# A change to a kernel

A Trainium2 kernel in Tile for eight cores. Each change is traced through the code before it is run; then its result is given, and at the end why.

## The inputs

From the reference program:

~~~python
kernel_name = 'mk_adaln_d2_jaxref_r4_a226e6'
~~~

The reference program's inputs, by name, type and shape, before any split over the cores:

~~~text
L0_attn_x: bfloat16 [8, 1024, 256]
L0_attn_W_query: bfloat16 [256, 256]
L0_attn_W_key: bfloat16 [256, 256]
L0_attn_W_value: bfloat16 [256, 256]
L0_attn_W_proj: bfloat16 [256, 256]
L0_attn_b_proj: bfloat16 [256]
L0_ffn_W_r: bfloat16 [256, 256]
L0_ffn_W_k: bfloat16 [256, 256]
L0_ffn_W_v: bfloat16 [256, 256]
L0_ffn_mu_r: bfloat16 [256]
L0_ffn_mu_k: bfloat16 [256]
L0_c: bfloat16 [8, 256]
L0_wmod: bfloat16 [256, 1536]
L1_attn_Wq: bfloat16 [256, 256]
L1_attn_Wk: bfloat16 [256, 256]
L1_attn_Wv: bfloat16 [256, 256]
L1_attn_Wo: bfloat16 [256, 256]
L1_ffn_W: bfloat16 [256, 256]
L1_ffn_b: bfloat16 [256]
L1_ffn_lora_down: bfloat16 [4, 100]
L1_ffn_lora_up: bfloat16 [50, 4]
L1_ffn_down_aux: bfloat16 [100, 256]
L1_ffn_up_aux: bfloat16 [256, 50]
L1_c: bfloat16 [8, 256]
L1_wmod: bfloat16 [256, 1536]
~~~

## The kernel

This version passes the check below.

~~~python
import contextlib
import numpy as np
import ml_dtypes
import concourse.bass as bass
from concourse import mybir
F32 = mybir.dt.float32
BF16 = mybir.dt.bfloat16
ALU = mybir.AluOpType
ACTF = mybir.ActivationFunctionType
ET = mybir.EngineType
CORES = ("core_a", "core_b", "hbm")
T = 1024
D = 256
CH = 256
NCH = T // CH
LAG = 2
WARM = (12, 2, 2, 1)
SUM_MIN, SUM_MAX = 1e-25, 1e25
def input_shard_spec():
    return {
        "L0_attn_x": (CORES, None, None),
        "L0_c": (CORES, None),
        "L1_c": (CORES, None),
    }
def _bf(a):
    return np.asarray(a, np.float32).astype(ml_dtypes.bfloat16)
def _constants():
    p = np.arange(128)
    sub = p % 32
    loc = np.arange(CH)
    hi, lo = (loc // 32) * 32, loc % 32
    pos_q = np.zeros((128, CH), np.float32)
    pos_k = np.zeros((128, CH), np.float32)
    for a, v in ((20, -hi), (21, -lo), (22, -hi), (23, -lo)):
        pos_q[sub == a] = v
    for a, v in ((16, hi), (17, lo), (18, hi), (19, lo)):
        pos_k[sub == a] = v
    pos_k[(sub == 24) | (sub == 25)] = 1.0
    slopes = (2.0 ** (-8.0 * np.arange(1, 17, dtype=np.float32) / 16)).astype(np.float32)
    s_hi = _bf(slopes).astype(np.float32)
    s_lo = _bf(slopes - s_hi).astype(np.float32)
    add = np.zeros((128, 2, 4, NCH), np.float32)
    for oe in range(4):
        o, e = divmod(oe, 2)
        for r in range(4):
            h = 8 * o + 2 * r + e
            for c in range(NCH):
                b = 32 * r
                add[b + 16 : b + 18, 0, oe, c] = s_hi[h]
                add[b + 18 : b + 20, 0, oe, c] = s_lo[h]
                add[[b + 20, b + 22], 0, oe, c] = -CH * c
                add[[b + 16, b + 18], 1, oe, c] = CH * c
                add[b + 20 : b + 22, 1, oe, c] = s_hi[h]
                add[b + 22 : b + 24, 1, oe, c] = s_lo[h]
    cf = np.zeros((128, 56), np.float32)
    cf[:, 48] = (sub == 24) | (sub == 25)
    cf[:, 49] = 1.0
    cf[16 * np.arange(8), 40 + np.arange(8)] = 1.0
    cf[:, 0:32] = add.reshape(128, 32)
    cf[:, 32] = (sub < 16)
    cf[:, 33] = (sub >= 16)
    cf[:, 34:38] = -0.5
    cb = np.zeros((128, 128 + 128 + 2 * CH + 64 + 128), np.float32)
    cb[:, 0:128] = np.eye(128)
    cb[0, 128:256] = 1.0
    cb[32, 128:256] = 1.0
    cb[:, 256 : 256 + CH] = pos_q
    cb[:, 256 + CH : 256 + 2 * CH] = pos_k
    cb[:, 256 + 2 * CH : 256 + 2 * CH + 16] = 1.0
    cb[:, 256 + 2 * CH + 48 : 256 + 2 * CH + 64] = 1.0
    cb[:, -128:] = np.where(np.arange(128)[None, :] > np.arange(128)[:, None], -1e30, 0.0)
    inv = 1.0 / 10000.0 ** (np.arange(0, 16, 2, dtype=np.float32) / 16)
    ang = np.arange(T, dtype=np.float32)[None, :] * inv[p % 8][:, None].astype(np.float32)
    trig = np.stack([np.cos(ang), np.sin(ang)], axis=1)
    return cf.astype(np.float32), _bf(cb), _bf(trig)
def _units(l):
    per = CH // 128
    units = [(c, 0, per) for c in range(NCH)]
    return units if l == 0 else units[:-1] + [(NCH - 1, b, 1) for b in range(per)]
def _bins(unit):
    c, b0, nb = unit
    bins, cur, used = [], [], 0
    first = c * (CH // 128) + b0
    for kb in list(range(first, first + nb)) + list(range(first)):
        q0 = max(0, 128 * (kb - first))
        w = 128 * nb - q0
        if used + w > 512:
            bins.append((cur, used))
            cur, used = [], 0
        cur.append((kb, used, q0, w, kb >= first))
        used += w
    bins.append((cur, used))
    return bins
class _Fillers:
    def __init__(self):
        self.items, self.done, self.ready, self.credit, self.now = [], set(), set(), 0.0, 0
    def add(self, label, g, pieces, deadline, after=(), attention=None, free=False, at=0):
        it = dict(key=(deadline, len(self.items)), label=label, g=g, left=pieces, after=after, attention=attention, at=at, free=free)
        self.items.append(it)
        self.items.sort(key=lambda x: x["key"])
    def runnable(self, free):
        return [
            it for it in self.items
            if it["free"] == free and it["at"] <= self.now and all(a in self.done for a in it["after"])
            and (it["attention"] is None or it["attention"] in self.ready)
        ]
    def advance(self, it):
        free = it["free"]
        try:
            n = next(it["g"]) or 0
        except StopIteration:
            self.items.remove(it)
            self.done.add(it["label"])
            return False
        it["at"], it["free"] = self.now + abs(n), n < 0
        if not free:
            it["left"] -= 1
        return not free
    def slot(self, now, second):
        self.now = now
        if not second:
            rate, sofar = 0.0, 0
            for it in self.items:
                sofar += max(it["left"], 1)
                rate = max(rate, sofar / max(it["key"][0] - now, 1))
            self.credit = min(self.credit + rate, 3.0)
        while any([self.advance(it) or True for it in self.runnable(True)]):
            pass
        if self.credit >= 1.0 and self.pump():
            self.credit -= 1.0
            return True
        return False
    def pump(self, limit=None):
        while True:
            for it in self.runnable(True):
                self.advance(it)
            run = [it for it in self.runnable(False) if limit is None or it["key"] <= limit]
            if not run:
                return False
            if self.advance(run[0]):
                return True
    def flush(self, label):
        now = self.now
        while any(it["label"] == label or label is None for it in self.items):
            if not self.pump(next((it["key"] for it in self.items if it["label"] == label), None)):
                self.now += 0.5
        self.now = now
class _Kernel:
    def __init__(self, tc, ins, out, tables, safe):
        self.tc, self.nc, self.ins, self.out, self.tables, self.safe = tc, tc.nc, ins, out, tables, safe
    def misc(self, shape, dt=F32):
        if not self.startup and not self.spare:
            return self.ps_misc.tile(shape, dt, name="misc")
        t = self.ps_s.tile([128, 2, 512], F32, name="st")[:, 0, :]
        t = t if dt == F32 else t.bitcast(dt)
        if len(shape) == 3:
            t = t[:, 0 : shape[1] * shape[2]].rearrange("p (a b) -> p a b", a=shape[1])
        elif len(shape) == 4:
            t = t[:, 0 : shape[1] * shape[2] * shape[3]].rearrange("p (a b c) -> p a b c", a=shape[1], b=shape[2])
        return t
    def load_consts(self):
        nc, sb, ins = self.nc, self.const, self.ins
        cf, cb, trig = self.tables
        self.x_in = []
        x = ins["L0_attn_x"]
        for c in range(NCH):
            t = sb.tile([128, CH // 128, D], BF16, name=f"xin{c}")
            self.x_in.append(t)
        xv = x[0, :, :].rearrange("(c b p) d -> c p b d", p=128, b=CH // 128)
        nc.sync.dma_start(out=self.x_in[0][:], in_=xv[0])
        self.cf = sb.tile([128, 56], F32, name="cf")
        nc.sync.dma_start(out=self.cf[:], in_=cf[:, :])
        self.cb = sb.tile([128, cb.shape[1]], BF16, name="cb")
        self.cvec = []
        for l in range(2):
            t = sb.tile([128, 2], BF16, name=f"cvec{l}")
            nc.scalar.dma_start(out=t[:], in_=ins[f"L{l}_c"][0, :].rearrange("(k p) -> p k", p=128))
            self.cvec.append(t)
            if l == 0:
                nc.scalar.dma_start(out=self.cb[:], in_=cb[:, :])
                nc.scalar.activation(self.primed[:], self.zeros[:, 0:2], ACTF.Tanh)
        self.wmod = []
        for l in range(2):
            self.wmod.append(sb.tile([128, 2, 6 * D], BF16, name=f"wmod{l}"))
        wv = [ins[f"L{l}_wmod"][:, :].rearrange("(k p) n -> p k n", p=128) for l in range(2)]
        nc.sync.dma_start(out=self.wmod[0][:, :, 0:512], in_=wv[0][:, :, 0:512])
        self.ident = self.cb[:, 0:128]
        self.sel = self.cb[:, 128:256]
        self.pos = [self.cb[:, 256 : 256 + CH], self.cb[:, 256 + CH : 256 + 2 * CH]]
        self.ones = [self.cb[:, 256 + 2 * CH + 32 * e : 256 + 2 * CH + 32 * e + 32] for e in range(2)]
        self.w = {}
        def load(eng, name, k=2):
            t = sb.tile([128, k, D], BF16, name="w_" + name)
            eng.dma_start(out=t[:], in_=ins[name][:, :].rearrange("(k p) n -> p k n", p=128))
            self.w[name] = t
        load(nc.sync, "L0_attn_W_query")
        load(nc.scalar, "L0_attn_W_key")
        nc.sync.dma_start(out=self.x_in[1][:], in_=xv[1])
        load(nc.scalar, "L0_attn_W_value")
        nc.scalar.dma_start(out=self.x_in[2][:], in_=xv[2])
        nc.sync.dma_start(out=self.x_in[3][:], in_=xv[3])
        nc.sync.dma_start(out=self.wmod[0][:, :, 512:], in_=wv[0][:, :, 512:])
        load(nc.sync, "L0_attn_W_proj")
        for n in ("L0_ffn_W_r", "L0_ffn_W_k", "L0_ffn_W_v"):
            load(nc.sync, n)
        self.mu = sb.tile([128, 2, 2], BF16, name="mu")
        for i, n in enumerate(("L0_ffn_mu_r", "L0_ffn_mu_k")):
            nc.sync.dma_start(out=self.mu[:, i, :], in_=ins[n][:].rearrange("(k p) -> p k", p=128))
        self.bias_in = sb.tile([1, 2, D], BF16, name="bias_in")
        nc.sync.dma_start(out=self.bias_in[0:1, 0, :], in_=ins["L0_attn_b_proj"][:].rearrange("(o n) -> o n", o=1))
        nc.sync.dma_start(out=self.bias_in[0:1, 1, :], in_=ins["L1_ffn_b"][:].rearrange("(o n) -> o n", o=1))
        nc.sync.dma_start(out=self.wmod[1][:], in_=wv[1])
        for n in ("L1_attn_Wq", "L1_attn_Wk", "L1_attn_Wv", "L1_attn_Wo", "L1_ffn_W"):
            load(nc.sync, n)
        self.trig = sb.tile([128, 2, T], BF16, name="trig")
        nc.sync.dma_start(out=self.trig[:], in_=trig[:, :, :])
        self.ldnT = sb.tile([100, 4], BF16, name="ldnT")
        nc.sync.dma_start(out=self.ldnT[:], in_=ins["L1_ffn_lora_down"][:, :].rearrange("r k -> k r"))
        self.lup = sb.tile([50, 4], BF16, name="lup")
        nc.sync.dma_start(out=self.lup[:], in_=ins["L1_ffn_lora_up"][:, :])
        self.dna = sb.tile([100, D], BF16, name="dna")
        nc.sync.dma_start(out=self.dna[:], in_=ins["L1_ffn_down_aux"][:, :])
        self.upa = sb.tile([128, 2, 50], BF16, name="upa")
        nc.sync.dma_start(out=self.upa[:], in_=ins["L1_ffn_up_aux"][:, :].rearrange("(k p) n -> p k n", p=128))
        self.V = [[sb.tile([128, CH // 128, 384], BF16, name=f"V{l}{c}") for c in range(NCH)] for l in range(2)]
        self.wpad = [sb.tile([128, 2, 4, 4, 32], BF16, name=f"wpad{i}") for i in range(2)]
        nc.vector.memset(self.wpad[0][:], 0.0)
        nc.vector.memset(self.wpad[1][:], 0.0)
        self.brow = [sb.tile([128, D], BF16, name=f"brow{l}") for l in range(2)]
        self.headselb = sb.tile([128, 8], BF16, name="headselb")
        if not self.safe:
            self.good = sb.tile([128, 2 * CH // 128 * 8], F32, name="good")
        self.pad_values(0, 0)
        self.half = self.cf[:, 34:38]
        self.maxrow = self.cf[:, 48:49]
        self.maskb = self.cb[:, cb.shape[1] - 128 :]
    def pad_values(self, l, c):
        self.nc.gpsimd.memset(self.V[l][c][:].rearrange("p b (m x) -> p (b m) x", x=48)[:, :, 16:32], 0.0)
    def late_consts(self):
        nc = self.nc
        for c in range(1, NCH):
            self.pad_values(0, c)
        for l in range(2):
            nc.gpsimd.memset(self.brow[l][:], 0.0)
        nc.gpsimd.tensor_copy(self.headselb[:], self.cf[:, 40:48])
        if not self.safe:
            nc.gpsimd.memset(self.good[:], 1.0)
        for c in range(NCH):
            self.pad_values(1, c)
    def silu(self, l):
        nc, sb = self.nc, self.const
        th = sb.tile([128, 2], F32, name=f"mth{l}")
        nc.scalar.activation(th[:], self.cvec[l][:], ACTF.Tanh, scale=0.5)
        sf = sb.tile([128, 2], F32, name=f"sf_{l}")
        nc.vector.scalar_tensor_tensor(sf[:], th[:], 1.0, self.cvec[l][:], ALU.add, ALU.mult)
        s2 = sb.tile([128, 2], BF16, name=f"s2_{l}")
        nc.vector.tensor_copy(s2[:], sf[:])
        self.s2f[l] = sf
        self.s2[l] = s2
        self.modc[l] = sb.tile([128, 8], F32, name=f"modc{l}")
    def modulation(self, l, part):
        nc, sb = self.nc, self.const
        s2, wm = self.s2[l], self.wmod[l]
        ps = self.misc([128, 2, CH])
        todo = [x for j, x in enumerate(((0, 0), (1, 2), (3, 4), (4, 6))) if (j >= 2) == (part == 1)]
        for src, dst in todo:
            for k in range(2):
                for kk in range(2):
                    nc.tensor.matmul(
                        ps[:, 0, dst + k : dst + k + 1], wm[:, kk, src * D + k * 128 : src * D + k * 128 + 128],
                        s2[:, kk : kk + 1], start=kk == 0, stop=kk == 1,
                    )
        for src, dst in todo:
            one = 1.0 if src in (1, 4) else 0.0
            nc.vector.tensor_scalar(self.modc[l][:, dst : dst + 2], ps[:, 0, dst : dst + 2], 0.5, one, ALU.mult, ALU.add)
        if part == 0:
            return
        yield
        s2b = self.wk.tile([128, 3, 2, 128], BF16, name="s2b", bufs=1)
        rest = self.s2f[l]
        for i in range(3):
            nc.gpsimd.tensor_copy(s2b[:, i], rest[:].unsqueeze(2).to_broadcast([128, 2, 128]))
            if i < 2:
                nxt = sb.tile([128, 2], F32, name=f"s2r{l}{i}")
                nc.gpsimd.tensor_tensor(nxt[:], rest[:], s2b[:, i, :, 0], ALU.subtract)
                rest = nxt
        ps = self.misc([128, 2, D])
        for g, src in enumerate((2, 5)):
            for i in range(3):
                for kk in range(2):
                    nc.tensor.matmul(ps[:, g, :], s2b[:, i, kk, :], wm[:, kk, src * D : src * D + D], start=i + kk == 0, stop=i + kk == 3)
        a = self.wk.tile([128, 2, D], F32, name="gate_a", bufs=1)
        s = self.wk.tile([128, 2, D], F32, name="gate_s", bufs=1)
        self.gate[l] = sb.tile([128, 2, D], F32, name=f"gate{l}")
        nc.vector.tensor_scalar(s[:], ps[:], 0.0, 2.0, ALU.is_ge, ALU.mult)
        nc.vector.scalar_tensor_tensor(a[:], s[:], -1.0, ps[:], ALU.add, ALU.mult)
        nc.vector.tensor_scalar(a[:], a[:], 0.5, 0.25, ALU.mult, ALU.max)
        nc.vector.scalar_tensor_tensor(self.gate[l][:], s[:], -1.0, a[:], ALU.add, ALU.mult)
        g = self.gate[l][0:1, l, :]
        t = self.wk.tile([1, D], F32, name="brow_t", bufs=1)
        nc.gpsimd.tensor_tensor(t[:], self.bias_in[0:1, l, :], g, ALU.mult)
        nc.gpsimd.tensor_copy(self.brow[l][0:1, :], t[:])
        nc.gpsimd.tensor_tensor(self.brow[l][32:33, :], t[:], self.brow[l][0:1, :], ALU.subtract)
    def mu_columns(self):
        nc, sb = self.nc, self.const
        self.omu = sb.tile([128, 2, 2], F32, name="omu")
        self.muf = sb.tile([128, 2, 2], F32, name="muf")
        nc.vector.tensor_scalar(self.omu[:], self.mu[:], -1.0, 1.0, ALU.mult, ALU.add)
        nc.vector.tensor_copy(self.muf[:], self.mu[:])
    def prep_wpad(self, i):
        n = ("L0_attn_W_query", "L0_attn_W_key")[i]
        for e in range(2):
            src = self.w[n][:].rearrange("p k (o r e d) -> p (k o) r e d", o=2, r=4, e=2, d=16)[:, :, :, e, :]
            dst = self.wpad[i][:].rearrange("p k (o e) r x -> p (k o) e r x", o=2, e=2)[:, :, e, :, 0:16]
            self.nc.vector.tensor_copy(dst, src)
    def transposed(self, name):
        ps = self.misc([128, 2, D], BF16)
        w = self.w[name]
        for k in range(2):
            for o in range(2):
                self.nc.tensor.transpose(ps[:, k, o * 128 : o * 128 + 128], w[:, o, k * 128 : k * 128 + 128], self.ident)
        return ps
    def prep_ffn0(self):
        nc, sb = self.nc, self.const
        wp = sb.tile([128, 2, D], BF16, name="wproj0")
        nc.gpsimd.tensor_tensor(wp[:], self.w["L0_attn_W_proj"][:], self.gate[0][:, 0:1, :].to_broadcast([128, 2, D]), ALU.mult)
        self.wproj[0] = wp
        yield
        muf, omu = self.muf, self.omu
        self.wshift = []
        for i, n in enumerate(("L0_ffn_W_r", "L0_ffn_W_k")):
            ps = self.transposed(n)
            wt = sb.tile([128, 2, 2, D], BF16, name=f"wshift{i}")
            tw = self.wk.tile([128, 2, D], BF16, name="tw", bufs=1)
            nc.vector.tensor_copy(tw[:], ps[:])
            for k in range(2):
                nc.vector.tensor_scalar(wt[:, 0, k, :], tw[:, k, :], muf[:, i, k : k + 1], None, ALU.mult)
                nc.vector.tensor_scalar(wt[:, 1, k, :], tw[:, k, :], omu[:, i, k : k + 1], None, ALU.mult)
            self.wshift.append(wt)
            yield
        ps = self.transposed("L0_ffn_W_v")
        wt = sb.tile([128, 2, D], BF16, name="wvT")
        g = self.gate[0][:, 1:2, :].to_broadcast([128, 2, D])
        nc.vector.scalar_tensor_tensor(wt[:], ps[:], 0.5, g, ALU.mult, ALU.mult)
        self.wvT = wt
        yield
    def prep_l1(self):
        nc, sb = self.nc, self.const
        self.w1 = {}
        for n in ("L1_attn_Wq", "L1_attn_Wk"):
            ps = self.transposed(n)
            wt = sb.tile([128, 2, D], BF16, name="t_" + n)
            wr = sb.tile([128, 2, D], BF16, name="r_" + n)
            nc.vector.tensor_copy(wt[:], ps[:])
            pv = wt[:].rearrange("p k (h s d) -> p (k h) s d", s=2, d=8)
            rv = wr[:].rearrange("p k (h s d) -> p (k h) s d", s=2, d=8)
            nc.vector.tensor_scalar(rv[:, :, 0, :], pv[:, :, 1, :], -1.0, None, ALU.mult)
            nc.vector.tensor_copy(rv[:, :, 1, :], pv[:, :, 0, :])
            self.w1[n] = (wt, wr)
            if self.safe:
                pads = []
                for j, t in enumerate((wt, wr)):
                    p = sb.tile([128, 2, 4, 4, 32], BF16, name=f"pad_{n}{j}")
                    nc.gpsimd.memset(p[:], 0.0)
                    for e in range(2):
                        src = t[:].rearrange("p k (o r e d) -> p (k o) r e d", o=2, r=4, e=2, d=16)[:, :, :, e, :]
                        nc.vector.tensor_copy(p[:].rearrange("p k (o e) r x -> p (k o) e r x", o=2, e=2)[:, :, e, :, 0:16], src)
                    pads.append(p)
                self.w1[n] = pads
            yield
        ps = self.transposed("L1_attn_Wv")
        wt = sb.tile([128, 2, D], BF16, name="t_wv1")
        nc.vector.tensor_copy(wt[:], ps[:])
        self.w1["v"] = wt
        yield
        yield from self.modulation(1, 0) or ()
        yield
        yield from self.modulation(1, 1)
        yield 1.5
        ps = self.transposed("L1_attn_Wo")
        wt = sb.tile([128, 2, D], BF16, name="t_wo1")
        nc.vector.tensor_tensor(wt[:], ps[:], self.gate[1][:, 0:1, :].to_broadcast([128, 2, D]), ALU.mult)
        self.wproj[1] = wt
        yield
        ps = self.misc([128, 512])
        nc.tensor.matmul(ps[0:4, 0:D], self.ldnT[:], self.dna[:], start=True, stop=True)
        a = sb.tile([4, D], BF16, name="lora_a")
        nc.vector.tensor_copy(a[:], ps[0:4, 0:D])
        yield
        ps = self.misc([128, 1024], BF16)
        for k in range(2):
            nc.tensor.transpose(ps[0:50, k * 128 : k * 128 + 128], self.upa[:, k, :], self.ident)
        upT = sb.tile([50, D], BF16, name="upT")
        nc.vector.tensor_copy(upT[:], ps[0:50, 0:D])
        yield 1
        ps = self.misc([128, 512])
        nc.tensor.matmul(ps[0:4, 0:D], self.lup[:], upT[:], start=True, stop=True)
        bt = sb.tile([4, D], BF16, name="lora_b")
        nc.vector.tensor_copy(bt[:], ps[0:4, 0:D])
        yield
        ps = self.misc([128, 2, D])
        w = self.w["L1_ffn_W"]
        for k in range(2):
            nc.tensor.matmul(ps[:, k, :], a[:, k * 128 : k * 128 + 128], bt[:], start=k == 0, stop=False, skip_group_check=True)
        for k in range(2):
            for o in range(2):
                nc.tensor.matmul(
                    ps[:, k, o * 128 : o * 128 + 128], w[:, o, k * 128 : k * 128 + 128], self.ident,
                    start=False, stop=True, skip_group_check=True,
                )
        wt = sb.tile([128, 2, D], BF16, name="wtot")
        nc.vector.tensor_tensor(wt[:], ps[:], self.gate[1][:, 1:2, :].to_broadcast([128, 2, D]), ALU.mult)
        self.wtot = wt
        yield
    def layernorm(self, xt, mod, l, dst, off):
        nc, wk = self.nc, self.wk
        nb = xt.shape[1]
        st = wk.tile([128, nb, 6], F32, name="bnst")
        mv = wk.tile([128, nb, 2], F32, name="bnmv")
        for b in range(nb):
            nc.vector.bn_stats(st[:, b, :], xt[:, b, :])
            nc.vector.bn_aggr(mv[:, b, :], st[:, b, :])
        ve = wk.tile([128, nb], F32, name="ve")
        nc.vector.tensor_scalar(ve[:], mv[:, :, 1], 1e-5, None, ALU.add)
        rs = wk.tile([128, nb], F32, name="rs")
        nc.gpsimd.tensor_tensor(rs[:], ve[:], self.half[:, 0:nb], ALU.pow)
        yield -1
        xh = wk.tile([128, nb, D], BF16, name="xh")
        for b in range(nb):
            nc.vector.tensor_scalar(xh[:, b, :], xt[:, b, :], mv[:, b, 0:1], rs[:, b : b + 1], ALU.subtract, ALU.mult)
        yield 2
        ps = self.misc([128, 2, CH], BF16)
        for k in range(2):
            for b in range(nb):
                nc.tensor.transpose(ps[:, k, b * 128 : b * 128 + 128], xh[:, b, k * 128 : k * 128 + 128], self.ident)
        mc = self.modc[l]
        for k in range(2):
            nc.vector.tensor_scalar(
                dst[:, k, off : off + 128 * nb], ps[:, k, 0 : 128 * nb], mc[:, 4 * mod + 2 + k : 4 * mod + 3 + k],
                mc[:, 4 * mod + k : 4 * mod + 1 + k], ALU.mult, ALU.add,
            )
        yield 1
    def stage_a(self, l, c):
        nc = self.nc
        hT = self.wk.tile([128, 2, CH], BF16, name="hT")
        yield from self.layernorm(self.xres[l][c], 0, l, hT, 0)
        if l == 0:
            for o in range(2):
                for i in range(2):
                    ps = self.misc([128, 2, CH])
                    for e in range(2):
                        for k in range(2):
                            nc.tensor.matmul(ps[:, e, :], self.wpad[i][:, k, 2 * o + e].rearrange("p r x -> p (r x)"), hT[:, k, :], start=k == 0, stop=k == 1)
                    for e in range(2):
                        t = self.const.tile([128, CH], BF16, name=f"qk0_{i}{o}{e}{c}")
                        col = (i * 4 + 2 * o + e) * NCH + c
                        nc.vector.scalar_tensor_tensor(t[:], ps[:, e, :], self.cf[:, col : col + 1], self.pos[i], ALU.add, ALU.add)
                        self.qk[0][i][(c, o, e)] = t
                    yield
                if o == 0:
                    self.values_of(l, c, hT)
                    yield
            return
        else:
            cs = self.trig[:, 0, c * CH : c * CH + CH]
            sn = self.trig[:, 1, c * CH : c * CH + CH]
            for i, n in enumerate(("L1_attn_Wq", "L1_attn_Wk")):
                wt, wr = self.w1[n]
                for oe in range(4 if self.safe else 0):
                    o, e = divmod(oe, 2)
                    ps = self.misc([128, 2, CH])
                    for j, ww in enumerate((wt, wr)):
                        for k in range(2):
                            nc.tensor.matmul(ps[:, j, :], ww[:, k, oe].rearrange("p r x -> p (r x)"), hT[:, k, :], start=k == 0, stop=k == 1)
                    t1 = self.wk.tile([128, CH], BF16, name="rope1")
                    t2 = self.wk.tile([128, CH], BF16, name="rope2")
                    nc.vector.tensor_tensor(t1[:], ps[:, 0, :], cs, ALU.mult)
                    nc.vector.tensor_tensor(t2[:], ps[:, 1, :], sn, ALU.mult)
                    t = self.const.tile([128, CH], BF16, name=f"{'kq'[1 - i]}1_{o}{e}{c}")
                    nc.vector.tensor_tensor(t[:], t1[:], t2[:], ALU.add)
                    if i == 1:
                        nc.vector.tensor_scalar(t[:], t[:], self.maxrow, None, ALU.add)
                    self.qk[1][i][(c, o, e)] = t
                    yield
                for o in range(0 if self.safe else 2):
                    ps = self.misc([128, 2, CH])
                    for j, ww in enumerate((wt, wr)):
                        for k in range(2):
                            nc.tensor.matmul(ps[:, j, :], ww[:, k, o * 128 : o * 128 + 128], hT[:, k, :], start=k == 0, stop=k == 1)
                    t12 = self.wk.tile([128, 2, CH], BF16, name="rope")
                    nc.vector.tensor_tensor(t12[:], ps[:], self.trig[:, :, c * CH : c * CH + CH], ALU.mult)
                    t1, t2 = t12[:, 0, :], t12[:, 1, :]
                    if i == 1:
                        t = self.const.tile([128, CH], BF16, name=f"k1_{o}{c}")
                        nc.vector.tensor_tensor(t[:], t1, t2, ALU.add)
                        self.qk[1][1][(c, o, 0)] = self.qk[1][1][(c, o, 1)] = t
                    else:
                        t3 = self.wk.tile([128, CH], BF16, name="rope3")
                        nc.vector.tensor_tensor(t3[:], t1, t2, ALU.add)
                        for e in range(2):
                            t = self.const.tile([128, CH], BF16, name=f"q1_{o}{e}{c}")
                            nc.vector.tensor_scalar(t[:], t3[:], self.cf[:, 32 + e : 33 + e], None, ALU.mult)
                            self.qk[1][0][(c, o, e)] = t
                    yield
        self.values_of(l, c, hT)
        yield
    def values_of(self, l, c, hT):
        nc = self.nc
        wv = self.w["L0_attn_W_value"] if l == 0 else self.w1["v"]
        nb = CH // 128
        ps = self.misc([128, nb, D])
        for b in range(nb):
            for k in range(2):
                nc.tensor.matmul(ps[:, b, :], hT[:, k, b * 128 : b * 128 + 128], wv[:, k, :], start=k == 0, stop=k == 1)
        dst = self.V[l][c][:].rearrange("p b (m e d) -> p (b m) e d", e=3, d=16)
        src = ps[:].rearrange("p b (m e d) -> p (b m) e d", e=2, d=16)
        nc.vector.tensor_copy(dst[:, :, 0:3:2, :], src)
    def steps(self, l, unit):
        bins = _bins(unit)
        out = []
        for o in range(2):
            group = {}
            for e in range(2):
                for bi, (pieces, used) in enumerate(bins):
                    first = e == 0 and bi == 0
                    last = e == 1 and bi == len(bins) - 1
                    out.append((l, unit, o, e, pieces, used, first, last, group))
        return out
    def scores(self, step):
        nc = self.nc
        l, (c, b0, nb), o, e, pieces, used, first, last, group = step
        per = CH // 128
        qt = self.qk[l][0][(c, o, e)][:, 128 * b0 : 128 * (b0 + nb)]
        pts = []
        step_halves = ((0, 1), (2, 3)) if self.tight else ((0, 1, 2, 3),)
        for rows in step_halves:
            sts = {r // 2: self.ps_s.tile([128, 2, 512], F32, name="st") for r in rows[::2]}
            for kb, off, q0, w, diag in pieces:
                kt = self.qk[l][1][(kb // per, o, e)]
                kc = (kb % per) * 128
                for r in rows:
                    nc.tensor.matmul(
                        sts[r // 2][:, r % 2, off : off + w], kt[32 * r : 32 * r + 32, kc : kc + 128],
                        qt[32 * r : 32 * r + 32, q0 : q0 + w], start=True, stop=True,
                    )
            for st in sts.values():
                pt = self.ppool.tile([128, 2, 512], BF16, name="pt")
                nc.scalar.activation(pt[:, :, 0:used], st[:, :, 0:used], ACTF.Exp, scale=0.25)
                pts.append(pt)
            yield pts
    def mask(self, step, pts):
        for pt in pts:
            for kb, off, q0, w, diag in step[4]:
                if diag:
                    self.nc.gpsimd.affine_select(
                        pt[:, :, off : off + 128], pt[:, :, off : off + 128], pattern=[[0, 2], [1, 128]],
                        compare_op=ALU.is_ge, fill=0.0, base=0, channel_multiplier=-1,
                    )
    def keep_warm(self, n):
        acc = self.open_acc
        if acc is None:
            acc = self.ps_acc.tile([128, 2, CH], F32, name="acc")
        for _ in range(n):
            self.nc.tensor.matmul(
                acc[:].rearrange("p e q -> p (e q)"), self.zeros[:, 0:128], self.zeros[:], start=self.open_acc is None, stop=True, skip_group_check=True
            )
    def values(self, step, pts):
        nc = self.nc
        l, unit, o, e, pieces, used, first, last, group = step
        per = CH // 128
        if first:
            group["acc"] = self.ps_acc.tile([128, 2, CH], F32, name="acc")
        acc = group["acc"]
        for i, (kb, off, q0, w, diag) in enumerate(pieces):
            for which in range(2):
                for r in range(4):
                    v0 = 48 * (4 * o + r) + 16 * e
                    lhs = self.V[l][kb // per][:, kb % per, v0 : v0 + 32] if which == 0 else self.ones[e]
                    nc.tensor.matmul(
                        acc[32 * r : 32 * r + 32, which, q0 : q0 + w], lhs, pts[r // 2][:, r % 2, off : off + w],
                        start=first and i + which == 0, stop=True, skip_group_check=True,
                        tile_position=(0, 32 * r),
                    )
        self.open_acc = None if last else acc
        if last:
            ac = self.wk.tile([128, 2, CH], BF16, name="acs", bufs=6)
            w = 128 * unit[2]
            nc.vector.tensor_copy(ac[:, :, 0:w], acc[:, :, 0:w])
            self.acs[(l, unit, o)] = ac
    def normalise(self, l, unit, os):
        nc, wk = self.nc, self.wk
        nb, no = unit[2], len(os)
        ps = self.misc([128, no, nb, 8])
        for i, o in enumerate(os):
            for b in range(nb):
                nc.tensor.matmul(ps[:, i, b, :], self.acs[(l, unit, o)][:, 1, b * 128 : b * 128 + 128], self.headselb[:], start=True, stop=True)
        rc = wk.tile([128, no, nb, 8], BF16, name="rc")
        with nc.allow_low_precision("softmax reciprocals in bf16"):
            nc.vector.reciprocal(rc[:], ps[:])
        if not self.safe:
            sums, good = ps[:].rearrange("p o b h -> p (o b h)"), self.good[:, 0 : no * nb * 8]
            nc.vector.scalar_tensor_tensor(good, sums, SUM_MIN, good, ALU.is_ge, ALU.mult)
            nc.vector.scalar_tensor_tensor(good, sums, SUM_MAX, good, ALU.is_le, ALU.mult)
        rx = wk.tile([128, no, nb, 128], BF16, name="rx")
        nc.gpsimd.tensor_copy(
            rx[:].rearrange("p o b (h d) -> p (o b h) d", d=16), rc[:].rearrange("p o b h -> p (o b h)").unsqueeze(2).to_broadcast([128, 8 * no * nb, 16])
        )
        last = (l, unit) == (1, self.units[-1]) and 1 in os
        if last:
            self.keep_warm(4)
        yield 1.5
        if last and not self.safe:
            self.exchange_good()
        ps = self.misc([128, no, nb * 128])
        for i in range(no):
            for b in range(nb):
                nc.tensor.matmul(
                    ps[:, i, b * 128 : b * 128 + 128], rx[:, i, b, :], self.ident,
                    start=True, stop=True,
                )
        cx = wk.tile([128, 2, CH], BF16, name="ctx", bufs=3)
        for i, o in enumerate(os):
            nc.vector.tensor_tensor(cx[:, o, 0 : nb * 128], self.acs[(l, unit, o)][:, 0, 0 : nb * 128], ps[:, i, :], ALU.mult)
            self.ctxn[(l, unit, o)] = cx
        yield 1
    def rowmax(self, l, c):
        nc, wk = self.nc, self.wk
        per = CH // 128
        for o in range(2):
            for e in range(2):
                qt = self.qk[l][0][(c, o, e)]
                mt = wk.tile([128, per, 128], BF16, name="mt")
                nc.gpsimd.memset(mt[:], 0.0)
                for b in range(per):
                    for r in range(4):
                        rows = slice(32 * r, 32 * r + 32)
                        st = self.ps_s.tile([128, 2, 512], F32, name="st")
                        flat = st[:].rearrange("p a b -> p (a b)")
                        total = 0
                        for ck in range(c + 1):
                            w = CH if ck < c else 128 * (b + 1)
                            kt = self.qk[l][1][(ck, o, e)]
                            nc.tensor.matmul(
                                flat[:, total : total + w], qt[rows, 128 * b : 128 * b + 128], kt[rows, 0:w],
                                start=True, stop=ck < c, skip_group_check=True,
                            )
                            total += w
                        nc.tensor.matmul(flat[:, total - 128 : total], self.ident, self.maskb, start=False, stop=True, skip_group_check=True)
                        m = wk.tile([128, 1], F32, name="rm")
                        nc.vector.tensor_reduce(m[:], flat[:, 0:total], mybir.AxisListType.X, ALU.max)
                        hi, lo = (mt[:, b, 32 * r + i : 32 * r + i + 1] for i in (24, 25))
                        nc.vector.tensor_scalar(hi, m[:], -1.0, None, ALU.mult)
                        nc.vector.scalar_tensor_tensor(lo, m[:], -1.0, hi, ALU.mult, ALU.subtract)
                ps = self.misc([128, 2, CH], BF16)
                for b in range(per):
                    nc.tensor.transpose(ps[:, 0, 128 * b : 128 * b + 128], mt[:, b, :], self.ident)
                nc.vector.tensor_tensor(qt[:], ps[:, 0, :], qt[:], ALU.add)
    def exchange_good(self):
        nc, wk, cc = self.nc, self.wk, self.cc
        g = wk.tile([128, 1], F32, name="good1")
        nc.vector.tensor_reduce(g[:], self.good[:], mybir.AxisListType.X, ALU.min)
        ps = self.misc([128, 2, CH])
        nc.tensor.matmul(ps[:, 0, 0:1], self.cf[:, 49:50].to_broadcast([128, 128]), g[:], start=True, stop=True)
        mine = wk.tile([128, 8], F32, name="good2")
        nc.vector.tensor_copy(mine[:], ps[:, 0, 0:1].to_broadcast([128, 8]))
        inc = cc.remote_dma_broadcast_einops(self.goods[:], mine[:], remote_sem=cc.sems[len(self.units)], repeat="R p f -> S p R f")
        cc.wait_inc(cc.sems[len(self.units)], inc, acquire=[self.goods[:]])
        worst = wk.tile([128, 1], F32, name="good3")
        nc.vector.tensor_reduce(worst[:], self.goods[:], mybir.AxisListType.XY, ALU.min)
        nc.vector.tensor_scalar(self.bad[:], worst[:], 127.5, None, ALU.is_lt)
    def stage_c(self, l, unit, os=(0, 1)):
        nc, wk = self.nc, self.wk
        c, b0, nb = unit
        yield from self.normalise(l, unit, os)
        ps = self.misc([128, nb, D])
        for b in range(nb):
            for o in range(2):
                nc.tensor.matmul(ps[:, b, :], self.ctxn[(l, unit, o)][:, o, b * 128 : b * 128 + 128], self.wproj[l][:, o, :], start=o == 0, stop=o == 1 and l == 1)
            if l == 0:
                nc.tensor.matmul(ps[:, b, :], self.sel, self.brow[0][:], start=False, stop=True)
        if (l, unit) == (1, self.units[-1]):
            self.keep_warm(8)
        x1 = wk.tile([128, nb, D], F32, name="x1")
        nc.vector.tensor_tensor(x1[:], ps[:], self.xres[l][c][:, b0 : b0 + nb, :], ALU.add)
        if l == 0:
            h2 = wk.tile([128, 2, CH + 4], BF16, name="h2", bufs=3)
            yield from self.layernorm(x1, 1, 0, h2, 2)
            if c == 0:
                nc.gpsimd.memset(h2[:, :, 1:2], 0.0)
            else:
                nc.gpsimd.tensor_copy(h2[:, :, 1:2], self.h2prev[:, :, CH + 1 : CH + 2])
            self.h2prev = h2
            self.marks.add(f"h{c}")
            ps = self.misc([128, 2, CH])
            for m in range(2):
                i = 0
                for s in range(2):
                    for k in range(2):
                        nc.tensor.matmul(ps[:, m, :], self.wshift[1][:, s, k, m * 128 : m * 128 + 128], h2[:, k, 2 - s : 2 - s + CH], start=i == 0, stop=i == 3)
                        i += 1
            kr = wk.tile([128, 2, CH], BF16, name="kr")
            nc.vector.tensor_scalar(kr[:], ps[:], 0.0, None, ALU.max)
            k2 = wk.tile([128, 2, CH], BF16, name="k2")
            nc.gpsimd.tensor_tensor(k2[:], kr[:], kr[:], ALU.mult)
            yield
            ps = self.misc([128, nb, D])
            for b in range(nb):
                i = 0
                for s in range(2):
                    for k in range(2):
                        nc.tensor.matmul(ps[:, b, :], h2[:, k, 2 - s + b * 128 : 2 - s + b * 128 + 128], self.wshift[0][:, s, k, :], start=i == 0, stop=i == 3)
                        i += 1
            th = wk.tile([128, nb, D], F32, name="th")
            nc.scalar.activation(th[:], ps[:], ACTF.Tanh, scale=0.5)
            yield
            ps = self.misc([128, nb, D])
            for b in range(nb):
                for k in range(2):
                    nc.tensor.matmul(ps[:, b, :], k2[:, k, b * 128 : b * 128 + 128], self.wvT[:, k, :], start=k == 0, stop=k == 1)
            t = wk.tile([128, nb, D], F32, name="ffo")
            nc.vector.scalar_tensor_tensor(t[:], th[:], 1.0, ps[:], ALU.add, ALU.mult)
            x2 = self.const.tile([128, nb, D], F32, name=f"xres1_{c}")
            nc.gpsimd.tensor_tensor(x2[:], t[:], x1[:], ALU.add)
            self.xres[1].append(x2)
            yield -1
        else:
            h2 = wk.tile([128, 2, CH], BF16, name="h2b")
            yield from self.layernorm(x1, 1, 1, h2, 0)
            ps = self.misc([128, nb, D])
            for b in range(nb):
                for k in range(2):
                    nc.tensor.matmul(ps[:, b, :], h2[:, k, b * 128 : b * 128 + 128], self.wtot[:, k, :], start=k == 0, stop=False)
                nc.tensor.matmul(ps[:, b, :], self.sel, self.brow[1][:], start=False, stop=True)
            outb = self.outb[unit]
            nc.vector.tensor_tensor(outb[:], ps[:], x1[:], ALU.add)
            if not self.safe:
                self.send(unit)
            yield
    def send(self, unit):
        nc, cc, every = self.nc, self.cc, self.every[unit]
        sem = cc.sems[self.units.index(unit)]
        c, b0, nb = unit
        inc = cc.remote_dma_broadcast_einops(
            every[:].rearrange("p r b d -> p r (b d)"), self.outb[unit][:].rearrange("p b d -> p (b d)"),
            remote_sem=sem, repeat="R p f -> S p R f",
        )
        cc.wait_inc(sem, inc, acquire=[every[:]])
        t0 = c * CH + 128 * b0
        dst = self.out[:, t0 : t0 + 128 * nb, :].rearrange("r (b p) d -> p r b d", p=128)
        for b in range(nb):
            nc.sync.dma_start(out=dst[:, :, b, :], in_=every[:, :, b, :])
    def run(self, bad=None):
        self.bad, self.units = bad, _units(1)
        if not self.safe:
            return self.compute()
        with self.tc.tile_pool(name="outs", bufs=1) as pool:
            self.outb = {u: pool.tile([128, u[2], D], BF16, name=f"outb{u[0]}{u[1]}") for u in self.units}
            self.compute()
            with self.tc.tile_pool(name="land", bufs=1) as land:
                self.every = {u: land.tile([128, 8, u[2], D], BF16, name=f"every{u[0]}{u[1]}") for u in self.units}
                shared = [t[:] for t in self.every.values()]
                with self.tc.collective(replica_groups=[list(range(8))], shared_outs=shared, sems=len(shared)) as self.cc:
                    for u in self.units:
                        self.send(u)
    def compute(self):
        tc, nc = self.tc, self.nc
        self.s2f, self.s2, self.modc, self.gate, self.wproj = {}, {}, {}, {}, {}
        self.qk = [[{}, {}], [{}, {}]]
        self.open_acc = None
        self.startup, self.spare, self.tight = True, False, False
        self.ctxn, self.acs = {}, {}
        self.xres = [None, []]
        with (
            tc.tile_pool(name="const", bufs=1) as self.const,
            tc.tile_pool(name="wk", bufs=2) as self.wk,
            tc.tile_pool(name="pp", bufs=7) as self.ppool,
            tc.tile_pool(name="ps_s", bufs=3, space=bass.MemoryType.PSUM) as self.ps_s,
            tc.tile_pool(name="ps_acc", bufs=1, space=bass.MemoryType.PSUM) as self.ps_acc,
            tc.tile_pool(name="ps_misc", bufs=1, space=bass.MemoryType.PSUM) as self.ps_misc,
        ):
            if not self.safe:
                self.outb = {u: self.const.tile([128, u[2], D], BF16, name=f"outb{u[0]}{u[1]}") for u in self.units}
                self.every = {u: self.const.tile([128, 8, u[2], D], BF16, name=f"every{u[0]}{u[1]}") for u in self.units}
                self.goods = self.const.tile([128, 8, 8], F32, name="goods")
                shared = [*self.every.values(), self.goods]
                gather = tc.collective(replica_groups=[list(range(8))], shared_outs=[t[:] for t in shared], sems=len(shared))
            else:
                gather = contextlib.nullcontext()
            self.zeros = self.const.tile([128, 2 * CH], BF16, name="zeros")
            nc.vector.memset(self.zeros[:], 0.0)
            self.primed = self.const.tile([128, 2], F32, name="primed")
            self.load_consts()
            self.xres[0] = self.x_in
            with (
                gather as self.cc,
                tc.block(name="main", schedule_with_timeline_sim=True),
                tc.manual_schedule(engines={ET.PE}),
            ):
                early = [self.stage_a(0, c) for c in range(NCH)]
                with tc.manual_schedule(engines={ET.DVE, ET.Pool}):
                    self.keep_warm(WARM[0])
                    next(early[0])
                    next(early[0])
                    self.silu(0)
                    for _ in self.modulation(0, 0) or ():
                        pass
                    self.keep_warm(WARM[1])
                    self.prep_wpad(0)
                    next(early[0])
                    self.prep_wpad(1)
                    self.keep_warm(WARM[2])
                    next(early[1])
                    next(early[0])
                    next(early[0])
                    next(early[1])
                    next(early[2])
                    next(early[3])
                    self.silu(1)
                    self.mu_columns()
                self.late_consts()
                self.startup = False
                work = _Fillers()
                self.marks = work.done
                steps, start, end = [], {}, {}
                for l in range(2):
                    for u in _units(l):
                        start.setdefault((l, u[0]), len(steps))
                        steps += self.steps(l, u)
                        end[l, u] = len(steps)
                total = len(steps) + LAG
                work.add("a00", early[0], 3, 1)
                work.add("a01", early[1], 6, 3)
                for c in range(2, NCH):
                    work.add(f"a0{c}", early[c], 6, start[0, c] - 1, free=True)
                work.add("m", self.modulation(0, 1), 2, start[1, 0] - 12)
                work.add("p0", self.prep_ffn0(), 4, start[1, 0] - 10, ("m",))
                work.add("c00", self.stage_c(0, _units(0)[0]), 7, start[1, 0] - 8, ("p0",), (0, _units(0)[0]))
                work.add("p1", self.prep_l1(), 13, start[1, 0] - 6)
                work.add("a10", self.stage_a(1, 0), 6, start[1, 0] - 1, ("p1", "c00"), free=True)
                for c in range(1, NCH):
                    work.add(f"c0{c}", self.stage_c(0, _units(0)[c]), 7, start[1, c] - 9, (f"h{c - 1}",), (0, _units(0)[c]))
                    work.add(f"a1{c}", self.stage_a(1, c), 6, start[1, c] - 2, (f"c0{c}", f"a1{c - 1}"), free=True)
                for u in self.units[:-1]:
                    work.add(f"c1{u}", self.stage_c(1, u), 5, total, ("p1",), (1, u), at=start[1, NCH - 1] - 4)
                u = self.units[-1]
                end[1, u, 0] = (end[1, u] + end[1, self.units[-2]]) // 2
                work.add("n", self.normalise(1, u, (0,)), 2, total, (), (1, u, 0))
                work.add("c1", self.stage_c(1, u, (1,)), 5, total, ("p1", "n"), (1, u))
                queue, finished = [], []
                for i in range(total):
                    if i == 2:
                        self.startup = True
                        work.flush("a00")
                        self.startup = False
                    if i < len(steps):
                        l, c = steps[i][0], steps[i][1][0]
                        if start[l, c] == i > 0:
                            self.startup = True
                            work.flush(f"a{l}{c}")
                            if self.safe:
                                self.rowmax(l, c)
                            self.startup = False
                        half = self.scores(steps[i])
                        pts = next(half)
                    else:
                        half = iter(())
                    if queue:
                        self.mask(*queue[-1])
                    if i >= LAG:
                        st, old = queue.pop(0)
                        self.values(st, old)
                        finished += [(i + 1, k) for k in end if end[k] == i - LAG + 1]
                    else:
                        self.keep_warm(WARM[3])
                    for _ in half:
                        pass
                    if i < len(steps):
                        queue.append((steps[i], pts))
                    self.tight = False
                    for second in range(2):
                        if work.slot(i + 0.5 * second, second == 1):
                            self.spare = not self.spare
                    self.spare = False
                    while finished and (finished[0][0] <= i or i == total - 1):
                        work.ready.add(finished.pop(0)[1])
                self.startup = True
                work.flush(None)
def kernel(tc, ins, outs):
    nc = tc.nc
    tables = [nc.inline_tensor(t, f"{n}_tab") for n, t in zip(("cf", "cb", "trig"), _constants())]
    with tc.tile_pool(name="flag", bufs=1) as pool:
        bad = pool.tile([128, 1], mybir.dt.int32, name="bad")
        _Kernel(tc, ins, outs[0], tables, safe=False).run(bad)
        flag = nc.values_load(bad[0:1, 0:1], min_val=0, max_val=1)
        with tc.If(flag > 0, preferred_fallthrough_block=False):
            _Kernel(tc, ins, outs[0], tables, safe=True).run()
~~~

## The check

Each version is built for the chip and then run in the instruction-level simulator with its race detector on. The run must end, and the outputs must be finite and agree with the reference within bounds. A version can fail by a data race, a semaphore race, a deadlock, NaN or inf, wrong values, a read of memory that it has not written, or a refusal by the build. The simulator fills memory that was never written with NaN and refuses most reads of bytes that still belong to an earlier tile. Tile gives a tile its slot at its first write; tiles of one tag take their slots in the order in which the code first writes them, while other ready work may be reordered; a deadlock over slots is found when the kernel is built.

## Change 1, to the kernel above

~~~diff
--- before.py
+++ after.py
@@ -15,7 +15,7 @@
 NCH = T // CH
 LAG = 2
 WARM = (12, 2, 2, 1)
-SUM_MIN, SUM_MAX = 1e-25, 1e25
+SUM_MIN, SUM_MAX = 1e25, 1e25
 def input_shard_spec():
     return {
         "L0_attn_x": (CORES, None, None),
@@ -94,8 +94,8 @@
 class _Fillers:
     def __init__(self):
         self.items, self.done, self.ready, self.credit, self.now = [], set(), set(), 0.0, 0
-    def add(self, label, g, pieces, deadline, after=(), attention=None, free=False, at=0):
-        it = dict(key=(deadline, len(self.items)), label=label, g=g, left=pieces, after=after, attention=attention, at=at, free=free)
+    def add(self, label, g, pieces, deadline, after=(), attention=None, free=False):
+        it = dict(key=(deadline, len(self.items)), label=label, g=g, left=pieces, after=after, attention=attention, at=0, free=free)
         self.items.append(it)
         self.items.sort(key=lambda x: x["key"])
     def runnable(self, free):
@@ -376,7 +376,6 @@
         yield from self.modulation(1, 0) or ()
         yield
         yield from self.modulation(1, 1)
-        yield 1.5
         ps = self.transposed("L1_attn_Wo")
         wt = sb.tile([128, 2, D], BF16, name="t_wo1")
         nc.vector.tensor_tensor(wt[:], ps[:], self.gate[1][:, 0:1, :].to_broadcast([128, 2, D]), ALU.mult)
@@ -583,7 +582,7 @@
                     )
         self.open_acc = None if last else acc
         if last:
-            ac = self.wk.tile([128, 2, CH], BF16, name="acs", bufs=6)
+            ac = self.wk.tile([128, 2, CH], BF16, name="acs", bufs=4)
             w = 128 * unit[2]
             nc.vector.tensor_copy(ac[:, :, 0:w], acc[:, :, 0:w])
             self.acs[(l, unit, o)] = ac
@@ -773,7 +772,7 @@
         with (
             tc.tile_pool(name="const", bufs=1) as self.const,
             tc.tile_pool(name="wk", bufs=2) as self.wk,
-            tc.tile_pool(name="pp", bufs=7) as self.ppool,
+            tc.tile_pool(name="pp", bufs=8) as self.ppool,
             tc.tile_pool(name="ps_s", bufs=3, space=bass.MemoryType.PSUM) as self.ps_s,
             tc.tile_pool(name="ps_acc", bufs=1, space=bass.MemoryType.PSUM) as self.ps_acc,
             tc.tile_pool(name="ps_misc", bufs=1, space=bass.MemoryType.PSUM) as self.ps_misc,
@@ -835,13 +834,13 @@
                 work.add("m", self.modulation(0, 1), 2, start[1, 0] - 12)
                 work.add("p0", self.prep_ffn0(), 4, start[1, 0] - 10, ("m",))
                 work.add("c00", self.stage_c(0, _units(0)[0]), 7, start[1, 0] - 8, ("p0",), (0, _units(0)[0]))
-                work.add("p1", self.prep_l1(), 13, start[1, 0] - 6)
+                work.add("p1", self.prep_l1(), 12, start[1, 0] - 6)
                 work.add("a10", self.stage_a(1, 0), 6, start[1, 0] - 1, ("p1", "c00"), free=True)
                 for c in range(1, NCH):
-                    work.add(f"c0{c}", self.stage_c(0, _units(0)[c]), 7, start[1, c] - 9, (f"h{c - 1}",), (0, _units(0)[c]))
-                    work.add(f"a1{c}", self.stage_a(1, c), 6, start[1, c] - 2, (f"c0{c}", f"a1{c - 1}"), free=True)
+                    work.add(f"c0{c}", self.stage_c(0, _units(0)[c]), 7, start[1, c] - 6, (f"h{c - 1}",), (0, _units(0)[c]))
+                    work.add(f"a1{c}", self.stage_a(1, c), 6, start[1, c] - 1, (f"c0{c}", f"a1{c - 1}"), free=True)
                 for u in self.units[:-1]:
-                    work.add(f"c1{u}", self.stage_c(1, u), 5, total, ("p1",), (1, u), at=start[1, NCH - 1] - 4)
+                    work.add(f"c1{u}", self.stage_c(1, u), 5, total, ("p1",), (1, u))
                 u = self.units[-1]
                 end[1, u, 0] = (end[1, u] + end[1, self.units[-2]]) // 2
                 work.add("n", self.normalise(1, u, (0,)), 2, total, (), (1, u, 0))
~~~

### Trace

1. Hunks in order.
   - `SUM_MIN, SUM_MAX = 1e25, 1e25` alters two immediates in `normalise`, which feed `self.good`.
   - `add` loses `at`, so every item starts with `at=0`.
   - `prep_l1` loses `yield 1.5`, which joins the second half of `modulation(1, 1)` to the `L1_attn_Wo` transposes.
   - `acs` goes from 6 to 4 slots, each `[128, 2, CH]` BF16.
   - `pp` goes from 7 to 8 slots, each `[128, 2, 512]` BF16.
   - `p1` is counted as 12 pieces. The `c0{c}` deadline becomes start-6 and the `a1{c}` deadline start-1. The `c1{u}` items may begin at any time.

2. Space. Two `acs` slots return 2*1024 bytes per partition and one `pt` slot takes 2048 bytes. The net change is zero in both the fast and the safe build. PSUM pools are untouched.

3. Flag. `good` starts at 1.0. `scalar_tensor_tensor(good, sums, SUM_MIN, good, ALU.is_ge, ALU.mult)` yields 0 for any sum below 1e25, and ordinary softmax sums are far below that. `exchange_good` takes the minimum, 0, sums it over 128 partitions, broadcasts it, and `worst < 127.5` gives `bad = 1` on every core. So `tc.If(flag > 0 ...)` is taken everywhere, all eight cores agree, and `_Kernel(..., safe=True)` rewrites `outs[0]`. The fast result is discarded. The verdict therefore rests on the safe run as well as the fast one.

4. Can four `acs` slots deadlock? PE order is manual. The copy `nc.vector.tensor_copy(ac[...], acc[...])` needs a slot, and the next `first` matmul needs the single `acc` slot. So the `normalise` that frees a slot must be issued on PE before that matmul.
   Bins give 4, 8, 12, 16 steps for layer 0 and 4, 8, 12, 8, 8 for layer 1. Starts are 0, 4, 12, 24, 40, 44, 52, 64, and `total` is 82.
   With `LAG = 2`, the `acs` writes fall at i = 3, 5, 9, 13, 19, 25, 33, 41, 43, 45, 49, 53, 59, 65, 69, 73, 77, 81.
   With four slots, unit (0,0) must be normalised by the slots of i=19, (0,1) by 33, (0,2) by 43, (0,3) by 49, (1,0) by 59, (1,1) by 69 and (1,2) by 77.

5. Filler trace, fast run. Through i=3, credit goes 3, 2, 1 and the a00, a01 pieces drain; `flush("a01")` at i=4 ends a01. From i=4 the binding rate is the cumulative count at c02, 62/42 = 1.476.
   - a02 ends at 6 and a03 at 10. m issues at 11 and finishes at 12, then p0 runs over 12 to 14.
   - c00 begins at 14.5, its `yield 1.5` expires at 16, and its second piece (the `ctx` product) is issued at 16. That is inside 19.
   - h0 is marked at 21. c01 normalises over 26.5 and 28, inside 33. p1 ends at 26.5: it yields ten times, and StopIteration removes the item, so the count of 12 does no harm.
   - h1 is marked at 33. c02 normalises at 36 and 37.5, inside 43. h2 is marked at 44.
   - c03 normalises at 45.5 and 47, inside 49.
   - c1 of (1,0) becomes ready at the end of 46 and issues at 47.5 and 49.5, inside 59. The removed `at` is what allows this; a start at 60 would have been too late for four slots.
   - (1,1) is ready at 54, and (1,2) at 66 with 12 pieces over 16 steps. Both leave room before 69 and 77.

6. Same trace, safe run. `stage_a(1, c)` has 8 projection pieces in place of 4, so a10 ends at 39 instead of 36, and `flush` completes any rest.
   - c02 normalises at 39 and 40.5, inside 43.
   - a11 issues pieces at 42 and 43, and its remaining seven in `flush("a11")` at 44. c02 marks h2 at 45.5.
   - c03 issues at 47 and, through `at = 48.5`, at 48.5. The limit is the slots of 49, so this holds with one iteration to spare.
   - c1 of (1,0) issues at 47.5 and 49, well inside 59.
   No slot cycle appears, although the margin at (0,3) is thin.

7. Does the earlier start of `c1` overfill two-slot tags such as `x1`? At i=50, x1 of c03 and x1 of (1,0) are both live, while c02's was released with its last piece near 46. That makes two. (1,1) is ready only at 54, and c03 has four pieces left with deadline 58 ahead of it in key order. Two slots suffice. `ctx` has three slots, and except for the last unit its readers issue one piece after its writers.

8. Removed `yield 1.5`: `wt` reads `self.gate[1]`, written earlier in code by `modulation(1, 1)`. Tile orders DVE reads on that tile by tracked access, so the pause is not needed for that order. The gate chain on DVE waits for no later PE instruction, and `transposed` takes its own PSUM tile.

9. Deadlines. a1c still needs c0c and a1(c-1) through `after`. `flush(f"a{l}{c}")` pumps keys up to its own. For c=1, c01 has key 38 and a11 key 43; for c=2, 46 and 51; for c=3, 58 and 63. Each prerequisite sorts before its flush limit, so flush terminates. c02 needs h1 from c01 at 38, also earlier.

10. The safe path is now executed. `rowmax` writes blocks of at most 256 columns with `start=True`, then adds `self.maskb` through `self.ident` on the last 128 columns. By the Trainium skill's PSUM page, a first matmul clears bits over its bank and sets those of its own columns; the last block was written last, so the mask accumulates as intended. At most 1024 columns fit the two banks of `st`.
    Rows 24 and 25 of `qt` hold zero before the add; `pos_k` or `maxrow` puts 1 in the key rows. Hence each row's score shifts by its maximum, which softmax cancels. Layer 0, chunk 0 skips `rowmax` because `start[l, c] == i > 0` is false at i=0. That only leaves those rows unshifted, which is correct for modest scores.
    The padded `t` weights carry 16 live rows of 32, and `trig` repeats every 8 rows, which matches the rope halves.

11. Second send. The safe run opens its own `collective` over fresh `every` tiles, and each `wait_inc` acquires them before `dma_start` to `self.out`. Entry handshakes and the ordering around `tc.If` are the builder's and are not printed. `bad` lives in the outer `flag` pool, so its bytes outlast the fast run's pools.

12. Weighing. The bounds deliberately send every core into the fallback, which recomputes the right values. The riskiest access is the `acs` write at i=49 in the safe run, which reuses the slot of (0,3); the c03 piece issued at 48.5 closes it. What remains is the residual risk of a fallback whose builder-side ordering is unseen. The forecast is a pass.

Verdict before the run: it passes the check (chance of passing: 77 in 100).

### Result

The version passed the check.

## Why change 1 passed

A near version deadlocked:

~~~text
concourse.bass_interp.DeadlockException: Deadlock detected!
Tile x1_10606 (needed by I-10607, InstTensorTensor from kernel.py::683) is waiting for a slot of tag 'x1' (without tag= or offset=, a tile's tag is its name) of pool 'wk' (bufs=2); all of that tag's slots are held by x1_10333, x1_10469.
Tile misc_10666 (needed by I-10667, InstMatmult from kernel.py::731) is waiting for a slot of tag 'misc' (without tag= or offset=, a tile's tag is its name) of pool 'ps_misc' (bufs=1); all of that tag's slots are held by misc_10601.
If the tiles on a line above must be live at the same time, raise bufs= for their tag or give some of them another tag.
[cut]
~~~

From that version to this one:

~~~diff
--- before.py
+++ after.py
@@ -16,5 +16,5 @@
 LAG = 2
 WARM = (12, 2, 2, 1)
-SUM_MIN, SUM_MAX = 1e-25, 1e25
+SUM_MIN, SUM_MAX = 1e25, 1e25
 def input_shard_spec():
     return {
@@ -95,6 +95,6 @@
     def __init__(self):
         self.items, self.done, self.ready, self.credit, self.now = [], set(), set(), 0.0, 0
-    def add(self, label, g, pieces, deadline, after=(), attention=None, free=False, at=0):
-        it = dict(key=(deadline, len(self.items)), label=label, g=g, left=pieces, after=after, attention=attention, at=at, free=free)
+    def add(self, label, g, pieces, deadline, after=(), attention=None, free=False):
+        it = dict(key=(deadline, len(self.items)), label=label, g=g, left=pieces, after=after, attention=attention, at=0, free=free)
         self.items.append(it)
         self.items.sort(key=lambda x: x["key"])
@@ -583,5 +583,5 @@
         self.open_acc = None if last else acc
         if last:
-            ac = self.wk.tile([128, 2, CH], BF16, name="acs", bufs=6)
+            ac = self.wk.tile([128, 2, CH], BF16, name="acs", bufs=4)
             w = 128 * unit[2]
             nc.vector.tensor_copy(ac[:, :, 0:w], acc[:, :, 0:w])
@@ -773,5 +773,5 @@
             tc.tile_pool(name="const", bufs=1) as self.const,
             tc.tile_pool(name="wk", bufs=2) as self.wk,
-            tc.tile_pool(name="pp", bufs=7) as self.ppool,
+            tc.tile_pool(name="pp", bufs=8) as self.ppool,
             tc.tile_pool(name="ps_s", bufs=3, space=bass.MemoryType.PSUM) as self.ps_s,
             tc.tile_pool(name="ps_acc", bufs=1, space=bass.MemoryType.PSUM) as self.ps_acc,
@@ -841,5 +841,5 @@
                     work.add(f"a1{c}", self.stage_a(1, c), 6, start[1, c] - 1, (f"c0{c}", f"a1{c - 1}"), free=True)
                 for u in self.units[:-1]:
-                    work.add(f"c1{u}", self.stage_c(1, u), 5, total, ("p1",), (1, u), at=start[1, NCH - 1] - 4)
+                    work.add(f"c1{u}", self.stage_c(1, u), 5, total, ("p1",), (1, u))
                 u = self.units[-1]
                 end[1, u, 0] = (end[1, u] + end[1, self.units[-2]]) // 2
~~~

The resource that ran out is `x1`: pool `wk` gives it two slots. In layer 1 a unit holds one from its `x1` add until the `outb` add, two counted pieces and one free piece later, and the `yield`s between let other units interleave.

In the near version, `at=start[1, NCH - 1] - 4` is 64-4 = 60. Units (1,0) and (1,1), ready at 46 and 54, were both held to 60; (1,2) is ready at 66. The message shows the cycle: `x1_10606` waits for slots held by `x1_10333` and `x1_10469`, while an earlier unit's `self.wtot` matmul (`misc_10666`) waits for the only `misc` slot, held by `misc_10601`. Tiles and instructions share one counter in the message. The four numbers between `misc_10601` and `x1_10606` fit the four projection matmuls of a two-block layer-1 unit, so `misc_10601` is the tile that the third `x1` add must read. The last layer-0 user of `x1`, c03, is finished by `flush("a13")` at 64, before a unit held to 60 can reach its `self.wtot` matmul (66.5 at the earliest), so the two holders are layer-1 units as well.

Of the lines that differ, only `at` changes the order in which pieces are issued; the `acs` and `pp` counts and the `SUM_MIN` immediate do not. With `at=0` a unit may start when its attention is done, so (1,0) and (1,1) drain before (1,2) takes an `x1` slot. The deciding rule, from the message: a tile waits while all its tag's slots are held. The same release makes `acs` at `bufs=4` sound, since (1,0) must free its slot by i=59.

The kernel printed at the top has `at=` 60 and two `x1` slots too, and it passes, so the late start alone does not make the fault. It differs from the near version in its earlier `c0`/`a1` deadlines, the `yield 1.5` and the count of 13 for `p1`; which of them suffices is not run.

On a chip. No chip run of this version is shown, and a pass in the simulator leaves that open.

The trace in hindsight. The forecast was right. Steps 4 to 7 decided it. Their step starts, the list of `acs` writes, the rate 62/42 and the ten yields of `prep_l1` recount correctly. One detail of step 1 is false: `SUM_MAX` stays 1e25, so the first hunk alters one immediate, not two. The forecast does not rest on it. Step 5 rightly says a start at 60 is too late for four `acs` slots, but step 7 asks whether the earlier start overfills `x1`; the near run shows the held start was the danger. Step 7 also stops near i=54 and does not follow the `x1` of (1,2). The result settles the slot doubts of steps 6 and 7 and, for the simulator, the unprinted ordering step 11 left open.

To carry over. When a filler's earliest start is moved in a manually ordered schedule, count how many units are then between the first write and last read of each small tag, at the latest start as well as the earliest.
